# A change to a kernel

A Trainium2 kernel in raw Bass. Each change is traced through the code before it is run; then its result is given, and at the end why.

## The inputs

From the reference program:

~~~python
kernel_name = 'mk_macaron_d4_jaxref_r8_e5b5d1'
~~~

The reference program's inputs, by name, type and shape:

~~~text
L0_attn_hidden_states: float32 [1, 1024, 256]
L0_attn_Wq: float32 [128, 256]
L0_attn_Wk: float32 [32, 256]
L0_attn_Wv: float32 [32, 256]
L0_attn_Wo: float32 [256, 128]
L0_attn_v_emb0: float32 [128]
L0_attn_v_emb1: float32 [128]
L0_attn_tau: float32 []
L0_ffn_wq_gate: int32 [704, 256]
L0_ffn_s_gate: float32 [704]
L0_ffn_wq_up: int32 [704, 256]
L0_ffn_s_up: float32 [704]
L0_ffn_wq_down: int32 [256, 704]
L0_ffn_s_down: float32 [256]
L1_attn_A_log: float32 [256, 16]
L1_attn_x_proj_w: float32 [32, 256]
L1_attn_x_proj_b: float32 [32]
L1_attn_dt_proj_w: float32 [256, 256]
L1_attn_dt_proj_b: float32 [256]
L1_attn_out_proj_w: float32 [256, 256]
L1_attn_out_proj_b: float32 [256]
L1_ffn_w_router: float32 [256, 16]
L1_ffn_we1: float32 [16, 256, 128]
L1_ffn_we3: float32 [16, 256, 128]
L1_ffn_we2: float32 [16, 128, 256]
L1_ffn_ws1: float32 [256, 512]
L1_ffn_ws3: float32 [256, 512]
L1_ffn_ws2: float32 [512, 256]
L2_attn_Wq: float32 [192, 256]
L2_attn_Wk: float32 [192, 256]
L2_attn_Wv: float32 [384, 256]
L2_attn_Wb: float32 [6, 256]
L2_attn_Wa: float32 [6, 256]
L2_attn_A_log: float32 [6]
L2_attn_dt_bias: float32 [6]
L2_attn_conv_wq: float32 [192, 4]
L2_attn_conv_wk: float32 [192, 4]
L2_attn_conv_wv: float32 [384, 4]
L2_attn_Wg: float32 [384, 256]
L2_attn_norm_w: float32 [64]
L2_attn_Wo: float32 [256, 384]
L2_ffn_ln_w: float32 [256]
L2_ffn_ff_ln_w: float32 [256]
L2_ffn_wq: float32 [256, 2048]
L2_ffn_wk: float32 [256, 512]
L2_ffn_wv: float32 [256, 512]
L2_ffn_wo: float32 [2048, 256]
L2_ffn_wg: float32 [256, 16]
L2_ffn_w1: float32 [16, 256, 256]
L2_ffn_w3: float32 [16, 256, 256]
L2_ffn_w2: float32 [16, 256, 256]
L3_attn_A_l: float32 [32, 32]
L3_attn_r_l: float32 [1]
L3_attn_B_l: float32 [32, 32]
L3_attn_C_l: float32 [32, 32]
L3_ffn_Wr: float32 [256, 8]
L3_ffn_Wg: float32 [8, 256, 256]
L3_ffn_Wu: float32 [8, 256, 256]
L3_ffn_Wd: float32 [8, 256, 256]
~~~

## The kernel

This version passes the check below. Parts that the changes do not touch are left out, as marked.

~~~python
from contextlib import ExitStack
import concourse.bass as bass
import numpy as np
from concourse import mybir
F32 = mybir.dt.float32
F32R = mybir.dt.float32r
BF16 = mybir.dt.bfloat16
I32 = mybir.dt.int32
ALU = mybir.AluOpType
ACT = mybir.ActivationFunctionType
AX = mybir.AxisListType
P = 128
T = 1024
D = 256
NT = T // P
KD = D // P
HALF = 512
NH = T // HALF
# ... lines 19 to 22 left out
class Core:
    def __init__(self, nc, dram):
        self.nc, self.dram = nc, dram
        self.n = 0
        self.used = []
# ... lines 28 to 38 left out
class Stage:
    def __init__(self, core):
        self.nc, self.core = core.nc, core
        core.n += 1
        self.tag = f"_{core.n}"
        self.stack = ExitStack()
        self.sems = []
    def sb(self, name, shape, dt=F32):
        return self.stack.enter_context(self.nc.sbuf_tensor(name + self.tag, shape, dt))
    def ps(self, name, shape):
        return self.stack.enter_context(self.nc.psum_tensor(name + self.tag, shape, F32))
    def sem(self, name):
        s = self.nc.alloc_semaphore(name + self.tag)
        self.sems.append(s)
        return s
# ... lines 54 to 56 left out
        core = self.core
# ... lines 58 to 61 left out
def chain(engine, semaphore, start=0):
# ... lines 63 to 91 left out
class Norm:
    def __init__(self, s, core, kind, weight=None):
        nc = core.nc
        self.nc, self.core, self.kind = nc, core, kind
        self.base = core.acc if kind == "rms" else core.x
        self.rows = s.sb("rows", [P, NT, D]) if kind == "both" else core.xn
        self.stats = s.sb("stats", [P, NT, 6])
        self.mv = s.sb("mean_var", [P, NT, 2])
        self.sq = s.sb("mean_square", [P, NT])
        self.std = s.sb("std", [P, 2, NT])
        self.rstd = s.sb("rstd", [P, 2, NT])
        self.shift = s.sb("minus_mean", [P, 2, NT])
        (self.step, self.var_ready, self.std_ready, self.shift_ready, self.even_rows, self.odd_rows,
         self.turned) = (s.sem(n) for n in (
             "norm_step", "var_ready", "std_ready", "shift_ready", "even_rows_ready", "odd_rows_ready", "rows_turned"))
        self.weight = weight
        if weight is not None:
            self.wcol = s.sb("wcol", [P, KD])
            self.w_loaded = s.sem("norm_weight_loaded")
# ... lines 111 to 192 left out
def layernorm(core, kind="plain", weight=None):
# ... lines 194 to 196 left out
    psT = s.ps("psT", [P, NH, KD, HALF])
# ... lines 198 to 230 left out
class Router:
    def __init__(self, s, core, name, experts, top, gain, rest=0, rest_gain=0.0):
        self.nc, self.core = core.nc, core
        self.name, self.experts, self.top, self.gain, self.rest, self.rest_gain = name, experts, top, gain, rest, rest_gain
        self.wr = s.sb("w_router", [P, KD, experts])
        self.w = [s.sb(f"w_router_part{m}", [P, KD, experts], F32R) for m in range(2)]
        self.lg = s.sb("logits", [P, NT, experts])
        self.top8 = s.sb("top8", [P, NT, 8])
        self.key8 = s.sb("key8", [P, NT, 8])
        self.cut = s.sb("cut", [P, NT, experts])
        self.kept = s.sb("kept", [P, NT, experts])
        self.ex = s.sb("exps", [P, NT, experts])
        self.den = s.sb("den", [P, NT])
        self.rden = s.sb("rden", [P, NT])
        self.lgT = s.sb("logitsT", [32, T])
        self.gT = s.sb("gatesT", [32, T])
        self.restrow = s.sb("rest_rows", [max(rest, 1), T])
        (self.loaded, self.rounded, self.split, self.lgT_ps, self.lgT_sb, self.logits, self.rel, self.exps, self.gates, self.gT_ps, self.gT_sb,
         self.stored, self.step, self.rest_set, self.rest_stored) = (s.sem(n) for n in (
             "router_loaded", "router_rounded", "router_split", "logitsT_psum", "logitsT_sbuf", "logits_ready", "shifted_ready", "exps_ready",
             "gates_ready", "gatesT_psum", "gatesT_sbuf", "gates_stored", "route_step", "rest_set", "rest_stored"))
# ... lines 252 to 332 left out
def norm_ffn(core, weights, chunks, gates_per_pair, routing=None, kind="plain", norm_weight=None):
# ... lines 334 to 339 left out
    W = 3 * D
# ... lines 341 to 377 left out
    with s.block() as block:
# ... lines 379 to 551 left out
        def _(dve):
# ... lines 553 to 555 left out
            for half in range(NH):
                for k in range(KD):
                    dve.wait_ge(x_round, 2 * half + k + 1)
                    first_part = xr[0][:, k, cols(half)].bitcast(F32)
# ... lines 560 to 620 left out
def l3_attention(core):
# ... lines 622 to 626 left out
    mask = s.sb("mask", [P, KD, D])
    uw = s.sb("uw", [R, 2, D])
    att = s.sb("att", [P, KD, D])
    xatt = s.sb("xatt", [R, D])
    add = s.sb("add", [P, NT, D])
# ... lines 632 to 639 left out
    with s.block() as block:
        @block.sync
        def _(sp):
            for sb, name, sem in zip((mats, rcol, mask), ("l3_abc", "l3_r", "l3_mask"), loads):
# ... lines 644 to 664 left out
        def _(act):
            act.wait_ge(uw_ps, 1)
            nc.scalar.activation(uw[:], psU[:], ACT.Copy).then_inc(uw_sb, 1)
# ... lines 668 to 670 left out
            nc.scalar.activation(xatt[:], psZ[0:R, 0, :], ACT.Copy).then_inc(xatt_sb, 1)
        @block.vector
        def _(dve):
# ... lines 674 to 676 left out
            nc.vector.tensor_tensor(att[:], att[:], mask[:], ALU.mult).then_inc(att_ready, 1)
# ... lines 678 to 688 left out
def l1_scan(core):
    nc, s = core.nc, Stage(core)
    x, xnT, ident = core.x, core.xnT, core.ident
    N = 16
    UNITS = 2 * N
# ... lines 694 to 724 left out
    whole = lambda ap: ap.rearrange("p h n -> p (h n)")
    with s.block() as block:
# ... lines 727 to 743 left out
        def _(pe):
# ... lines 745 to 760 left out
            for u in range(UNITS):
                pe.wait_ge(hc_done, u + 1)
                for half in range(NH):
                    add = nc.tensor.matmul(psY[:, u % 2, half, :], ident[:],
                                           hc[:, u % 2, half * HALF:(half + 1) * HALF],
                                           start=u < 2, stop=u >= UNITS - 2)
                add.then_inc(y_added, 1)
# ... lines 768 to 776 left out
        def _(act):
# ... lines 778 to 808 left out
            for c in range(KD):
                for half in range(NH):
                    nc.scalar.activation(yT[:, c, half * HALF:(half + 1) * HALF], psY[:, c, half, :],
                                         ACT.Copy).then_inc(y_sb, 1)
        @block.gpsimd
        def _(pool):
            pool.wait_ge(loads["l1_bout"], 16)
            nc.gpsimd.tensor_tensor(x[:], x[:], outb[:].unsqueeze(1).to_broadcast([P, NT, D]), ALU.add).then_inc(biased, 1)
# ... lines 817 to 825 left out
        def _(dve):
            dve.wait_ge(aexp, 1)
            nc.vector.tensor_scalar(nega[:], nega[:], -1.0, None, ALU.mult).then_inc(nega_done, 1)
            for c in range(KD):
                dve.wait_ge(ln_done, c + 1)
                nc.vector.tensor_tensor(dt[:, c, :], za[:, c, :], zr[:, c, :], ALU.add).then_inc(dt_done, 1)
# ... lines 832 to 843 left out
            for u in range(UNITS):
# ... lines 845 to 851 left out
                nc.vector.tensor_tensor_scan(hs[:, c, :], whole(psP[:, c, :, :]), dbx[:, c, :], 0.0, ALU.mult,
                                             ALU.add).then_inc(scan_done, 1)
            dve.wait_ge(biased, 1)
            xb = x[:, :, :].rearrange("p (b t) d -> p b (t d)", b=4)
            for b in range(4):
                dve.wait_ge(out_ps, b + 1)
                nc.vector.tensor_tensor(xb[:, b, :], psP[:, b // 2, b % 2, :], xb[:, b, :], ALU.add)
    s.close()
class GroupAttention:
# ... lines 861 to 867 stand in the diff
        self.k0 = [s.sb(f"first_keys_part{m}", [P, 2 * P], F32R) for m in range(2)]
        self.v = s.sb("v_parts", [P, NT, P], F32R)
        self.p = s.sb("probs", [P, 4, T])
        self.pT = [s.sb(f"probsT_part{m}", [P, self.PLACES, 4, P], F32R) for m in range(2)]
        self.shift = s.sb("o_second", [dv, HALF])
        self.negmax = s.sb("neg_max", [P, self.UNITS])
        self.rowsum = s.sb("row_sum", [P, self.UNITS])
        self.rinv = s.sb("row_inverse", [P, self.UNITS])
# ... lines 876 to 904 stand in the diff
        nc = self.nc
        nc.vector.tensor_copy(self.ident16[:], self.ident[:])
        nc.vector.tensor_copy(self.mask16[:], self.mask[:]).then_inc(self.const16, 1)
        dve.sem_inc(self.kept, 1)
    def run(self, engine, groups, start, step):
# ... lines 910 to 912 left out
        with engine.Fori(0, groups - 1) as g:
            for s in range(self.UNITS):
                step(g, s, False)
        for s in range(self.UNITS):
# ... lines 917 to 922 stand in the diff
            if not self.exists(n, last):
                return
# ... lines 925 to 940 left out
        def turn(g, n, last):
            if not self.exists(n, last):
# ... lines 943 to 982 stand in the diff
        nc = self.nc
        def exp(g, n, last):
            if not self.exists(n, last):
                return
# ... lines 987 to 993 stand in the diff
                                 accum_out=self.rowsum[:, at:at + 1]).then_inc(self.exped, 1)
        def step(g, s, last):
            if s % 4 == 3 and s > 0:
                act.wait_ge(self.valued, NT * g + s // 4 + 1)
                act.wait_ge(self.kept, NT * g + s // 4 + 1)
                nc.scalar.activation(self.shift[:], self.psO[64:64 + self.dv, :], ACT.Copy).then_inc(self.shifted, 1)
            exp(g, s + 7, last)
# ... lines 1001 to 1018 stand in the diff
            if self.exists(n, last):
                pool.wait_ge(self.inverted, self.UNITS * g + n + 1)
                w, at = self.blocks(n) * P, n % self.UNITS
                self.nc.gpsimd.tensor_tensor(self.p[:, n % 4, 0:w], self.p[:, n % 4, 0:w],
                                             self.rinv[:, at:at + 1].to_broadcast([P, w]),
                                             ALU.mult).then_inc(self.scaled, 1)
            self.hooks.pool_step(pool, g, s, last)
        self.run(pool, groups, lambda: None, step)
    def dve(self, dve, groups):
        nc = self.nc
        def maximum(g, n, last):
# ... lines 1030 to 1032 left out
            scores, at = self.psS[:, n % 2, :, :].rearrange("p b w -> p (b w)"), n % self.UNITS
            nc.vector.tensor_reduce(self.negmax[:, at:at + 1], scores[:, 0:self.blocks(n) * P], AX.X, ALU.max,
# ... lines 1035 to 1038 left out
        def step(g, s, last):
            n = s + 6
            if self.exists(n, last):
                dve.wait_ge(self.exped, self.UNITS * g + n + 1)
                at = n % self.UNITS
                nc.vector.reciprocal(self.rinv[:, at:at + 1], self.rowsum[:, at:at + 1]).then_inc(self.inverted, 1)
            maximum(g, s + 8, last)
            if s % 4 == 3 and s > 0:
                dve.wait_ge(self.shifted, NT * g + s // 4 + 1)
                for half in range(2):
                    pick = lambda ap: ap.rearrange("p (k h w) -> p k h w", h=2, w=P)[:, :, half, :]
                    done = self.hooks.keep(dve, g, self.tile(s), half, pick(self.psO[0:self.dv, :]),
                                           pick(self.shift[:]))
                done.then_inc(self.kept, 1)
# ... lines 1053 to 1066 stand in the diff
        pass
    def pe_step(self, pe, g, s, last):
        pass
    def act_step(self, act, g, s, last):
        pass
    def pool_step(self, pool, g, s, last):
        pass
    def dve_step(self, dve, g, s, last):
        pass
class Splits(Hooks):
# ... lines 1077 to 1080 left out
    def setup(self, s, nc, att, v_all, dv):
        self.nc, self.att, self.v_all, self.dv = nc, att, v_all, dv
# ... lines 1083 to 1085 left out
        to, n = g + n // 32, n % 32
# ... lines 1087 to 1106 left out
    def round_values(self, to, blocks):
        self.nc.gpsimd.tensor_copy(self.att.v[:, blocks, 0:self.dv],
                                   self.v_all[:, blocks, bass.ds(to * self.dv, self.dv)]).then_inc(self.v_round, 1)
# ... lines 1110 to 1132 left out
        if last or s not in self.ROUND_AT:
# ... lines 1134 to 1139 left out
    def pool_step(self, pool, g, s, last):
# ... lines 1141 to 1144 left out
        if s == 28:
            pool.wait_ge(self.att.valued, NT * g + 7)
            self.round_values(g + 1, slice(1, NT))
        if s == 31:
            pool.wait_ge(self.att.valued, NT * g + 8)
# ... lines 1150 to 1158 left out
            self.split_values(dve, g + 1, 1, slice(0, 1))
class L2Hooks(Splits):
    PROJECT = (1, 3, 5, 7, 10, 13)
# ... lines 1162 to 1167 stand in the diff
        nc = core.nc
        self.core, self.hT, self.acc = core, core.xnT, core.acc
        self.rope = s.sb("rope", [P, 2, T])
        self.wp = s.sb("w_group", [P, KD * (D + P)])
        self.wo = s.sb("w_o_group", [P, KD, D])
        self.oT = s.sb("oT", [P, KD, P])
        self.rot = s.sb("rotated", [P, 2, 2, HALF])
# ... lines 1175 to 1188 stand in the diff
                return kind, j
        return None, None
    def unit(self, u):
        pair, half = self.PIECES[u]
        return 0 if pair is None else pair + 1, half
# ... lines 1194 to 1207 stand in the diff
    def multiply(self, out, in_, u, r):
# ... lines 1209 to 1219 stand in the diff
    def copy_raw(self, act, to, u, bank):
        if u >= 2 or not isinstance(to, int):
            act.wait_ge(self.rotated, self.UNITS * to + u - 1)
        self.nc.scalar.activation(self.raw[:, u % 2, :], bank, ACT.Copy).then_inc(self.raw_done, 1)
    def swap_halves(self, sp, to, u):
        sp.wait_ge(self.raw_done, self.UNITS * to + u + 1)
# ... lines 1226 to 1228 left out
    def add(self, pool, to, u):
        pool.wait_ge(self.rotated, self.UNITS * to + u + 1)
        self.nc.gpsimd.tensor_tensor(self.whole[:, self.slot(u), :], self.rot[:, u % 2, 0, :], self.rot[:, u % 2, 1, :],
                                     ALU.add).then_inc(self.whole_done, 1)
# ... lines 1233 to 1242 left out
    def round_piece(self, to, i):
        if self.is_keys(i):
            first, _, whole = self.key_parts(i)
# ... lines 1246 to 1253 left out
    def split_piece(self, engine, to, i):
        if self.is_keys(i):
            first, second, whole = self.key_parts(i)
            e = self.nc.vector if i == 1 else self.nc.gpsimd
            return e.tensor_tensor(second, whole, first.bitcast(F32), ALU.subtract)
        pair, half = self.PIECES[i]
        cols = slice(half * HALF, (half + 1) * HALF)
        for m in range(2):
            rows, other = slice(64 * m, 64 * m + 64), slice(64 - 64 * m, 128 - 64 * m)
            if m:
                engine.wait_ge(self.part_split, 4 * to + 2 * (1 - half) + pair + 1)
            done = self.nc.gpsimd.tensor_tensor(self.att.q[other, 2 * pair + m, cols],
                                                self.whole[rows, 2 + 2 * pair + half, :],
                                                self.att.q[rows, 2 * pair + m, cols].bitcast(F32), ALU.subtract)
            if m == 0:
                done.then_inc(self.part_split, 1)
        return done
# ... lines 1271 to 1281 stand in the diff
            last = self.nc.tensor.matmul(self.late_banks[t % 2], self.hT[:, k, t * P:(t + 1) * P], self.wv[:, k, :],
                                         start=k == 0, stop=k == KD - 1)
        last.then_inc(self.v_ps, 1)
# ... lines 1285 to 1319 stand in the diff
        super().pool_step(pool, g, s, last)
        if s == -2:
            pool.wait_ge(self.v_sb, NT)
            self.round_values(0, slice(1, NT))
            self.round_values(0, slice(0, 1))
    def dve_step(self, dve, g, s, last):
        super().dve_step(dve, g, s, last)
        self.last = last
        if s == -1:
            self.split_values(dve, 0, 0, slice(1, NT))
            self.split_values(dve, 0, 1, slice(0, 1))
        if s in self.SWAPPED_AT and not last:
            self.rotate_swapped(dve, g + 1, self.SWAPPED_AT[s])
# ... lines 1333 to 1345 stand in the diff
    G, DV = 8, 64
# ... lines 1347 to 1353 stand in the diff
    psS = att.psS
# ... lines 1355 to 1361 stand in the diff
        def _(sp):
            def load(to, tile, name, sem):
                sp.dma_start(tile[:], core.dram[name][to]).then_inc(sem, 16)
            norm.load(sp)
            load(0, hooks.wp, "l2_wgroup", hooks.wp_loaded)
            sp.dma_start(hooks.rope[:], core.dram["l2_rope"]).then_inc(rope_loaded, 16)
            sp.dma_start(att_mask[:], core.dram["l2_mask"]).then_inc(mask_loaded, 16)
            sp.dma_start(wv[:], core.dram["l2_wv"]).then_inc(wv_loaded, 16)
            load(0, hooks.wo, "l2_wo", hooks.wo_loaded)
            for u in range(hooks.UNITS):
                hooks.swap_halves(sp, 0, u)
            load(1, hooks.wp, "l2_wgroup", hooks.wp_loaded)
            with sp.Fori(0, G - 2) as g:
# ... lines 1375 to 1385 stand in the diff
            norm.pool(pool)
            for u in range(3):
                hooks.add(pool, 0, u)
            hooks.pool_split(pool, 0, 0, lambda: None)
            hooks.add(pool, 0, 3)
            hooks.pool_split(pool, 0, 2, lambda: pool.wait_ge(hooks.whole_done, 4))
            for u in (4, 5):
                hooks.add(pool, 0, u)
            for i in (3, 4, 5, hooks.FIRST_KEYS):
                hooks.pool_split(pool, 0, i, lambda: pool.wait_ge(hooks.whole_done, 6))
            att.pool(pool, G)
        @block.tensor
        def _(pe):
            norm.pe(pe, lambda half, k: psS[:, half, k, :])
            pe.wait_ge(hooks.wp_loaded, 16)
            for u in range(hooks.UNITS):
# ... lines 1402 to 1408 stand in the diff
            pe.wait_ge(att.const16, 1)
            att.pe(pe, G)
# ... lines 1411 to 1417 stand in the diff
                hooks.round_piece(0, i).then_inc(hooks.rounded, 1)
            norm.act(act)
            act.wait_ge(norm.w_loaded, 16)
            for half in range(NH):
                act.wait_ge(norm.turned, half + 1)
                nc.scalar.activation(hT[:, 0, half * HALF:(half + 1) * HALF], psS[:, half, 0, :], ACT.Copy,
# ... lines 1424 to 1431 left out
            for t in range(3):
                hooks.copy_values(act, t)
                round_piece(3 + t)
            round_piece(hooks.FIRST_KEYS)
            att.act(act, G)
        @block.vector
        def _(dve):
            norm.dve(dve)
            dve.wait_ge(norm.w_loaded, 16)
            for half in range(NH):
                dve.wait_ge(norm.turned, half + 1)
                nc.vector.tensor_scalar(hT[:, 1, half * HALF:(half + 1) * HALF], psS[:, half, 1, :],
                                        norm.wcol[:, 1:2], None, ALU.mult).then_inc(odd_ready, 1)
            dve.wait_ge(mask_loaded, 16)
# ... lines 1446 to 1458 stand in the diff
class L0Hooks(Splits):
    def __init__(self, core, s, rows):
        self.qs = s.sb("q_whole", [P, 4, T])
        self.ks = s.sb("k_whole", [P, T])
        self.oG = s.sb("o_group", [rows, 4, T])
        self.q_loaded = [s.sem(f"q_loaded{i}") for i in range(8)]
        self.k_loaded = [s.sem(f"k_loaded{i}") for i in range(2)]
        self.stored = s.sem("o_stored_plus_one")
    def whole_ready(self, act, to):
        for sem in self.k_loaded + self.q_loaded:
# ... lines 1469 to 1478 left out
    def round_piece(self, to, i):
        first, _, whole = self.parts(i)
        return self.nc.scalar.activation(first, whole, ACT.Copy)
    def split_piece(self, engine, to, i):
        first, second, whole = self.parts(i)
        if i < self.FIRST_KEYS and self.PIECES[i][0] is not None:
            first, whole = first[64:P], whole[64:P]
        e = self.nc.vector if i == 1 else self.nc.gpsimd
        return e.tensor_tensor(second, whole, first.bitcast(F32), ALU.subtract)
    def keep(self, dve, g, tile, half, first, second):
        if half == 0 and tile == GroupAttention.ORDER[0]:
            dve.wait_ge(self.stored, 16 * g + 16)
        out = self.oG[:].rearrange("p (k h) t -> p k h t", h=2)[:, :, half, tile * P:(tile + 1) * P]
        return self.nc.vector.tensor_tensor(out, first, second, ALU.add)
def l0_attention(core):
    nc, s = core.nc, Stage(core)
    x, xnT, ident = core.x, core.xnT, core.ident
    G, NB, W, H = 4, 8, 4, 16
    HN = H * NB
    KV = G * NB
# ... lines 1499 to 1505 stand in the diff
    wk = s.sb("w_k", [P, KD, KV])
    wv = s.sb("w_v", [P, KD, KV])
    wo = s.sb("w_o", [P, D])
# ... lines 1509 to 1517 left out
    oT = s.sb("oT", [HN, T])
    hooks.setup(s, nc, att, v_all, NB)
# ... lines 1520 to 1527 left out
    q_ps, q_tanh, q_scaled, k_ps, k_tanh, v_ps, v_sb = (s.sem(n) for n in (
# ... lines 1529 to 1536 left out
    with s.block() as block:
        @block.sync
        def _(sp):
# ... lines 1540 to 1551 left out
            for i in range(8):
                at = 64 * (i % 2) + F
                sp.dma_start(qs[at:at + 1, i // 2, :], irow[:]).then_inc(i_loaded[i], 16)
            sp.wait_ge(k_tanh, NH)
            for w in range(W):
                late = W - 1 - w
                sp.dma_start(k_rows[w, :, late:T], kT[:, 0:T - late]).then_inc(k_stored[w], 16)
            sp.wait_ge(q_scaled, 1)
            for w in range(W):
                late = W - 1 - w
                sp.dma_start(q_rows[w, :, late:T], qT[:, 0:T - late]).then_inc(q_stored[w], 16)
# ... lines 1563 to 1568 left out
            def load_queries(g):
                for i in range(8):
                    at = 64 * (i % 2)
                    sp.dma_start(qs[at:at + F, i // 2, :],
                                 q_rows[:, bass.ds((4 * g + i // 2) * NB, NB), :]).then_inc(q_loaded[i], 16)
            def load_keys(g):
                for i in range(2):
                    sp.dma_start(ks[64 * i:64 * i + F, :], k_rows[:, bass.ds(g * NB, NB), :]).then_inc(k_loaded[i], 16)
# ... lines 1577 to 1588 left out
            sp.wait_ge(stored, 16 * G + 16)
            sp.dma_start(oT[:], core.o_rows.rearrange("h p t -> (h p) t")).then_inc(oT_loaded, 16)
        @block.gpsimd
        def _(pool):
# ... lines 1593 to 1598 left out
            pool.wait_ge(v_sb, NT)
# ... lines 1600 to 1602 left out
        def _(pe):
# ... lines 1604 to 1622 left out
            last.then_inc(v_ps, 1)
            pe.wait_ge(v_sb, NT)
# ... lines 1625 to 1634 left out
        def _(act):
# ... lines 1636 to 1644 left out
            act.wait_ge(v_ps, 1)
            act.wait_ge(v_zero, 1)
            for t in range(NT):
                rows = P if t < NT - 1 else P - 1
                nc.scalar.activation(v_all[0:rows, t, :], att.psO[0:rows, t * KV:(t + 1) * KV], ACT.Sigmoid,
                                     scale=itau[0:rows, 0:1]).then_inc(v_sb, 1)
# ... lines 1651 to 1657 left out
        def _(dve):
# ... lines 1659 to 1672 left out
            nc.vector.memset(oT[:, 0:1], 0.0).then_inc(mixed, 1)
            dve.wait_ge(mixed, 1)
            nc.vector.tensor_scalar(o_neg[:], oT[:], -1.0, 1.0, ALU.mult, ALU.add).then_inc(mixed, 1)
# ... lines 1676 to 1678 left out
            nc.vector.scalar_tensor_tensor(oT[:], oT[:], emb[:, 1:2], o_neg[:], ALU.mult,
                                           ALU.add).then_inc(mixed, 1)
# ... lines 1681 to 1685 left out
class Delta:
    H, DK, DV = 6, 32, 64
    QK = 2 * H * DK
    V = H * DV
    CH = QK + V
    CT = CH // P
    def __init__(self, core):
        self.memory = s = Stage(core)
        H = self.H
        self.nat = s.sb("qkv", [P, NT, self.CH])
        self.beta = s.sb("beta", [P, NT, H])
        self.g = s.sb("log_decay", [P, NT, H])
        self.eg = s.sb("decay_from_start", [P, NT, H])
        self.ek = s.sb("decay_to_end", [P, NT, H])
        self.ec = s.sb("decay_of_chunk", [P, NT, H])
        self.tri = s.sb("triangles", [P, 3, P])
        self.o = s.sb("o", [P, NT, self.V])
def l2_delta_inputs(core, d):
    nc, s = core.nc, Stage(core)
    xnT, ident = core.xnT, core.ident
    H, DK, CT = d.H, d.DK, d.CT
# ... lines 1707 to 1723 left out
    ps = s.ps("ps", [P, 4, HALF])
    psT = s.ps("psT", [P, 2, HALF])
# ... lines 1726 to 1729 left out
    pad_set, const_set, proj, raw_done, conv_step, conv_done, silu_done, turned, nat_done = (s.sem(n) for n in (
# ... lines 1731 to 1737 left out
    with s.block() as block:
# ... lines 1739 to 1749 left out
        def _(pe):
            pe.wait_ge(ld["l2_wqkv"], 16)
            def project(c):
                for half in range(NH):
                    if c >= 2:
                        pe.wait_ge(raw_done, 2 * c + half - 3)
                    for k in range(KD):
                        last = nc.tensor.matmul(ps[:, c % 2 * 2 + half, :], w[:, k, c * P:(c + 1) * P],
                                                xnT[:, k, half * HALF:(half + 1) * HALF],
                                                start=k == 0, stop=k == KD - 1)
                    last.then_inc(proj, 1)
            def turn(c):
                pe.wait_ge(silu_done, c + 1)
                for half in range(NH):
# ... lines 1764 to 1769 left out
                    last.then_inc(turned, 1)
# ... lines 1771 to 1790 left out
        def _(act):
            def evacuate(c):
                if c >= 2:
                    act.wait_ge(conv_done, c - 1)
                for half in range(NH):
                    act.wait_ge(proj, 2 * c + half + 1)
                    nc.scalar.activation(raw[:, c % 2, K - 1 + half * HALF:K - 1 + (half + 1) * HALF],
                                         ps[:, c % 2 * 2 + half, :], ACT.Copy).then_inc(raw_done, 1)
# ... lines 1799 to 1801 left out
            for c in range(CT):
# ... lines 1803 to 1805 left out
                if c >= 2:
                    act.wait_ge(turned, 2 * c - 2)
# ... lines 1808 to 1823 left out
        def _(dve):
# ... lines 1825 to 1827 left out
            def convolve(c):
                dve.wait_ge(raw_done, 2 * c + 2)
# ... lines 1830 to 1839 left out
            def keep(c):
                for half in range(NH):
                    dve.wait_ge(turned, 2 * c + half + 1)
# ... lines 1843 to 1875 left out
def l2_delta_chunks(core, d):
    nc, s = core.nc, Stage(core)
    ident = core.ident
    H, DK, DV, QK = d.H, d.DK, d.DV, d.QK
# ... lines 1880 to 1897 left out
    S = s.sb("state", [DK, H, DV])
# ... lines 1899 to 1902 left out
    ps = s.ps("ps", [P, 8, HALF])
# ... lines 1904 to 2194 left out
def l2_delta_output(core, d):
    nc, s = core.nc, Stage(core)
    x, xnT, ident = core.x, core.xnT, core.ident
    H, DV, V = d.H, d.DV, d.V
    VT = V // P
    wg = s.sb("w_gate", [P, KD, V])
    wo = s.sb("w_out", [P, VT, D])
# ... lines 2202 to 2205 left out
    oT = s.sb("oT", [P, VT, T])
    ps = s.ps("ps", [P, 4, HALF])
    psT = s.ps("psT", [P, 4, HALF])
    ld = {n: s.sem(n + "_loaded") for n in ("l2_wg", "l2_norm_w", "l2_dwo")}
    gate_ps, gate_sb, step, ms_done, sqrt_done, gated, turned, oT_sb, out_ps = (s.sem(n) for n in (
# ... lines 2211 to 2284 left out
    core = Core(nc, dram)
# ... lines 2286 to 2288 left out
        core.x = sb("x_residual", [P, NT, D])
        core.xn = sb("xn", [P, NT, D])
        core.acc = sb("acc", [P, NT, D])
        core.xnT = sb("xnT", [P, KD, T])
        core.ident = sb("ident", [P, P])
        core.eps = sb("eps", [P, 2])
        core.gates = nc.dram_tensor("gate_rows", (20, T), F32, kind="Internal").ap()
        core.q_steps = nc.dram_tensor("q_steps", (4, P, T), F32, kind="Internal").ap()
        core.k_steps = nc.dram_tensor("k_steps", (4, 32, T), F32, kind="Internal").ap()
        core.o_rows = nc.dram_tensor("o_rows", (16, 8, T), F32, kind="Internal").ap()
        core.bc_rows = nc.dram_tensor("bc_rows", (32, T), F32, kind="Internal").ap()
# ... lines 2300 to 2327 left out
def ffn_chunks(w1, w3, w2):
    chunks = w1.shape[1] // P
# ... lines 2330 to 2341 left out
def layouts(a):
# ... lines 2343 to 2370 left out
    groups = []
# ... lines 2372 to 2374 left out
        groups.append(np.concatenate([c for w in (wq, wk) for c in cols(w)], axis=1))
# ... lines 2376 to 2405 left out
    mask = np.ones((P, KD, D), np.float32)
# ... lines 2407 to 2409 left out
def kernel(**inputs):
# ... lines 2411 to 2413 left out
    dram = {name: nc.dram_tensor(f"in_{name}", a.shape, mybir.dt.from_np(a.dtype), kind="ExternalInput").ap()
            for name, a in arrays.items()}
    dram["out"] = nc.dram_tensor("out", (T, D), F32, kind="ExternalOutput").ap()
# ... lines 2417 to 2419 left out
~~~

## The check

Each version is built for the chip and then run in the instruction-level simulator with its race detector on. The run must end, and the outputs must be finite and agree with the reference within bounds. A version can fail by a data race, a semaphore race, a deadlock, NaN or inf, wrong values, a read of memory that it has not written, or a refusal by the build. The simulator fills memory that was never written with NaN and refuses most reads of bytes that still belong to an earlier tile. The race detector takes semaphore waits and drains, with what follows from them, as order. Queue order serves between TensorE's matmuls and transposes, except in the row-tile case below; on another engine it does not order a compute instruction's write after an earlier compute instruction's read, whatever the distance. It also counts as data races, when nothing orders them, two engines on one PSUM bank and 32-partition quadrant, reads included; two matmuls from different row tiles of one tiling mode into one bank and quadrant; and two Pool instructions in which different Q7 cores both read or both write the same 16 partitions, the cores being counted from each operand's start partition. A wait on an engine's compute instruction covers its earlier compute instructions. Most reads of SBUF or PSUM bytes last written under another tensor's name are refused, padding included.

## Change 1, to the kernel above

~~~diff
--- before.py
+++ after.py
@@ -861,7 +861,8 @@
     UNITS = 4 * NT
     ORDER = (4, 3, 5, 2, 6, 1, 7, 0)
     PLACES = 10
-    def __init__(self, s, nc, ident, dv, mask, hooks):
+    BANKS = 3
+    def __init__(self, s, nc, ident, dv, mask, hooks, groups):
         self.nc, self.ident, self.dv, self.mask, self.hooks = nc, ident, dv, mask, hooks
         self.q = s.sb("q_parts", [P, 4, T], F32R)
         self.k = [s.sb(f"k_part{m}", [P, T], F32R) for m in range(2)]
@@ -876,29 +877,47 @@
         self.ident16 = s.sb("ident_bf16", [P, P], BF16)
         self.mask16 = s.sb("mask_bf16", [P, P], BF16)
         self.psS = s.ps("psS", [P, 2, 2, HALF])
-        self.psT = s.ps("psT", [P, 2, HALF])
+        self.psT = s.ps("psT", [P, self.BANKS, HALF])
         self.psO = s.ps("psO", [P, HALF])
         (self.const16, self.scored, self.maxed, self.exped, self.inverted, self.scaled, self.valued, self.shifted,
          self.kept) = (s.sem(n) for n in (
              "bf16_constants", "scores_done", "max_done", "exp_done", "inverse_done", "probs_scaled", "pv_done",
              "o_second_done", "o_done_plus_one"))
-        self.turned = [s.sem(f"transposed{b}") for b in range(2)]
-        self.first = [s.sem(f"first_part{b}") for b in range(2)]
-        self.emptied = [s.sem(f"second_part{b}") for b in range(2)]
-        self.listed = []
-        chunk = 0
-        for n in range(self.UNITS):
-            k = -(-self.blocks(n) // 4)
-            self.listed.append(list(range(chunk, chunk + k)))
-            chunk += k
-        self.per_group, self.per_bank = chunk, chunk // 2
-        assert chunk % 2 == 0
+        self.filled = [s.sem(f"bank{b}_filled") for b in range(self.BANKS)]
+        self.first = [s.sem(f"bank{b}_first_part") for b in range(self.BANKS)]
+        self.emptied = [s.sem(f"bank{b}_emptied") for b in range(self.BANKS)]
+        self.groups = groups
+        self.uses = []
+        for at in range(-4, self.UNITS - 4):
+            self.uses += [("chunk", at + 4, j) for j in range(-(-self.blocks(at + 4) // 4))]
+            self.uses += [(kind, at % self.UNITS, 0) for s_, kind, _ in hooks.JOBS if s_ == at % self.UNITS]
+        self.uses += [None] * (-len(self.uses) % self.BANKS)
     def tile(self, n):
         return self.ORDER[n // 4 % NT]
     def blocks(self, n):
         return self.tile(n) + 1
     def chunks(self, n):
-        return [c + self.per_group * (n // self.UNITS) for c in self.listed[n % self.UNITS]]
+        return [(n // self.UNITS, self.uses.index(("chunk", n % self.UNITS, j))) for j in range(-(-self.blocks(n) // 4))]
+    def job_use(self, s):
+        return (1 if s >= self.UNITS - 4 else 0), next(i for i, u in enumerate(self.uses) if u and u[0] != "chunk" and u[1] == s)
+    def counted(self, at, bank, kinds, first, last):
+        late = self.UNITS - 4
+        return sum(u is not None and i % self.BANKS == bank and u[0] in kinds and not (last and u[0] == "project")
+                   and not (first and u[0] != "chunk" and u[1] >= late) for i, u in enumerate(self.uses[:at]))
+    def before(self, g, use, last, kinds=("chunk", "project", "output")):
+        ahead, at = use
+        bank, period = at % self.BANKS, g + ahead
+        if isinstance(period, int) and period == 0:
+            return self.counted(at, bank, kinds, True, last)
+        whole = self.counted(len(self.uses), bank, kinds, False, False)
+        if isinstance(period, int) and period == self.groups:
+            done = whole * (period - 2) + self.counted(len(self.uses), bank, kinds, False, True)
+            kinds = tuple(k for k in kinds if k != "chunk")
+        else:
+            done = whole * (period - 1)
+        return done + self.counted(len(self.uses), bank, kinds, True, False) + self.counted(at, bank, kinds, False, last)
+    def bank(self, use):
+        return use[1] % self.BANKS
     def place(self, quad):
         return 0 if quad % 2 else self.PLACES - self.blocks(4 * quad)
     def constants(self, dve):
@@ -917,6 +936,10 @@
             step(groups - 1, s, True)
     def exists(self, n, last):
         return 0 <= n and not (last and n >= self.UNITS)
+    def wait_empty(self, pe, g, use, last):
+        n = self.before(g, use, last)
+        if not isinstance(n, int) or n > 0:
+            pe.wait_ge(self.emptied[self.bank(use)], n)
     def pe(self, pe, groups):
         nc = self.nc
         def scores(g, n, last):
@@ -943,40 +966,40 @@
                 return
             pe.wait_ge(self.scaled, self.UNITS * g + n + 1)
             for j, c in enumerate(self.chunks(n)):
-                if c >= 2:
-                    pe.wait_ge(self.emptied[c % 2], self.per_bank * g + c // 2)
+                self.hooks.before_turn(pe, g, c)
+                self.wait_empty(pe, g, c, last)
                 for b in range(4 * j, min(self.blocks(n), 4 * j + 4)):
-                    done = nc.tensor.transpose(self.psT[:, c % 2, (b % 4) * P:(b % 4 + 1) * P],
+                    done = nc.tensor.transpose(self.psT[:, self.bank(c), (b % 4) * P:(b % 4 + 1) * P],
                                                self.p[:, n % 4, b * P:(b + 1) * P], self.ident[:])
-                done.then_inc(self.turned[c % 2], 1)
-        def values(g, s):
+                done.then_inc(self.filled[self.bank(c)], 1)
+        def values(g, s, last):
             quad, r = s // 4, s % 4
             if s < 0 or r == 3:
                 return
             blocks = self.blocks(s)
             lo, hi = r * blocks // 3, (r + 1) * blocks // 3
             if lo == 0 and hi > 0:
-                done = self.chunks(4 * quad + 3)[-1]
-                for c in (done - 1, done):
-                    pe.wait_ge(self.emptied[c % 2], self.per_bank * g + c // 2 + 1)
+                latest = {self.bank(c): c for n in range(4 * quad, 4 * quad + 4) for c in self.chunks(n)}
+                for bank, c in latest.items():
+                    pe.wait_ge(self.emptied[bank], self.before(g, c, last) + 1)
                 pe.wait_ge(self.kept, NT * g + quad + 1)
             for i in range(lo, hi):
                 b = blocks - 1 - i
                 self.hooks.before_values(pe, g, quad, b)
                 for m in range(2):
-                    last = nc.tensor.matmul(
+                    done = nc.tensor.matmul(
                         self.psO[:], self.v[:, b, :],
                         self.pT[m][:, self.place(quad) + b, :, :].rearrange("p h w -> p (h w)"),
                         start=i == 0 and m == 0, stop=i == blocks - 1 and m == 1)
             if r == 2:
-                last.then_inc(self.valued, 1)
+                done.then_inc(self.valued, 1)
         def start():
             scores(0, 0, False)
             scores(0, 1, False)
         def step(g, s, last):
             scores(g, s + 8, last)
             turn(g, s + 4, last)
-            values(g, s)
+            values(g, s, last)
             self.hooks.pe_step(pe, g, s, last)
         self.run(pe, groups, start, step)
     def act(self, act, groups):
@@ -987,7 +1010,7 @@
             act.wait_ge(self.maxed, self.UNITS * g + n + 1)
             if n >= 4:
                 c = self.chunks(n - 4)[-1]
-                act.wait_ge(self.turned[c % 2], self.per_bank * g + c // 2 + 1)
+                act.wait_ge(self.filled[self.bank(c)], self.before(g, c, last) + 1)
             w, at = self.blocks(n) * P, n % self.UNITS
             scores = self.psS[:, n % 2, :, :].rearrange("p b w -> p (b w)")
             nc.scalar.activation(self.p[:, n % 4, 0:w], scores[:, 0:w], ACT.Exp, bias=self.negmax[:, at:at + 1],
@@ -1001,18 +1024,18 @@
             n = s + 4
             if self.exists(n, last):
                 for j, c in enumerate(self.chunks(n)):
-                    act.wait_ge(self.turned[c % 2], self.per_bank * g + c // 2 + 1)
+                    act.wait_ge(self.filled[self.bank(c)], self.before(g, c, last) + 1)
                     if n >= 8:
                         act.wait_ge(self.valued, NT * g + n // 4 - 1)
                     out, in_ = self.piece(0, n, j, c)
-                    nc.scalar.activation(out, in_, ACT.Copy).then_inc(self.first[c % 2], 1)
+                    nc.scalar.activation(out, in_, ACT.Copy).then_inc(self.first[self.bank(c)], 1)
             self.hooks.act_step(act, g, s, last)
         self.run(act, groups, lambda: exp(0, 0, False), step)
     def piece(self, m, n, j, c):
         b, e = 4 * j, min(self.blocks(n), 4 * j + 4)
         at = self.place(n // 4)
         return (self.pT[m][:, at + b:at + e, n % 4, :],
-                self.psT[:, c % 2, 0:(e - b) * P].rearrange("p (b w) -> p b w", w=P))
+                self.psT[:, self.bank(c), 0:(e - b) * P].rearrange("p (b w) -> p b w", w=P))
     def pool(self, pool, groups):
         def step(g, s, last):
             n = s + 6
@@ -1053,14 +1076,17 @@
             n = s + 4
             if self.exists(n, last):
                 for j, c in enumerate(self.chunks(n)):
-                    dve.wait_ge(self.first[c % 2], self.per_bank * g + c // 2 + 1)
+                    dve.wait_ge(self.first[self.bank(c)], self.before(g, c, last, ("chunk",)) + 1)
                     out, in_ = self.piece(1, n, j, c)
                     first, _ = self.piece(0, n, j, c)
                     nc.vector.tensor_tensor(out, in_, first.bitcast(F32), ALU.subtract).then_inc(
-                        self.emptied[c % 2], 1)
+                        self.emptied[self.bank(c)], 1)
             self.hooks.dve_step(dve, g, s, last)
         self.run(dve, groups, start, step)
 class Hooks:
+    JOBS = ()
+    def before_turn(self, pe, g, use):
+        pass
     def before_scores(self, pe, g, n):
         pass
     def before_values(self, pe, g, quad, b):
@@ -1162,6 +1188,7 @@
     OUTPUT = (4, 8, 12, 16, 20, 24, 28, 31)
     JOBS = sorted([(s, "project", u) for u, s in enumerate(PROJECT)] + [(s, "output", q) for q, s in enumerate(OUTPUT)])
     UNITS = len(PROJECT)
+    VALUES_AT = {-6: (3, 4), -5: (5, 6), -4: (7,)}
     SWAPPED_AT = {s + 2: u for u, s in enumerate(PROJECT)}
     ADD_AT = {s + 3: u for u, s in enumerate(PROJECT)}
     def __init__(self, core, s):
@@ -1175,14 +1202,16 @@
         self.raw = s.sb("qk_raw", [P, 2, HALF])
         self.swap = s.sb("qk_swapped", [P, 2, HALF])
         self.whole = s.sb("qk_whole", [P, 6, HALF])
-        self.share = s.ps("share", [P, HALF])
-        (self.wp_loaded, self.wo_loaded, self.share_ps, self.share_read, self.raw_done, self.rotated,
+        (self.wp_loaded, self.wo_loaded, self.first_ps, self.first_read, self.raw_done, self.rotated,
          self.whole_done) = (s.sem(n) for n in (
-             "w_group_loaded", "w_o_loaded", "share_psum", "share_read", "raw_copied", "rotated", "qk_whole_done"))
+             "w_group_loaded", "w_o_loaded", "first_projections_psum", "first_projections_read", "raw_copied",
+             "rotated", "qk_whole_done"))
         self.swap_loaded = [s.sem(f"swap_loaded{i}") for i in range(2)]
-    def jobs_before(self, g, s, last):
-        jobs = [j for j in self.JOBS if not last or j[1] == "output"]
-        return self.UNITS + len(self.JOBS) * g + sum(j[0] < s for j in jobs)
+    def share(self, s):
+        return self.att.psT[:, self.att.bank(self.att.job_use(s)), :]
+    def wait_filled(self, engine, g, s, last):
+        use = self.att.job_use(s)
+        engine.wait_ge(self.att.filled[self.att.bank(use)], self.att.before(g, use, last) + 1)
     def job(self, s, last):
         for at, kind, j in self.JOBS:
             if at == s and not (last and kind == "project"):
@@ -1194,14 +1223,14 @@
     def slot(self, u):
         which, half = self.unit(u)
         return 2 * which + half
-    def project(self, u, out):
+    def project(self, u, out, done_sem):
         which, half = self.unit(u)
         at, step = (KD * D, P) if which == 0 else ((which - 1) * P, D)
         for k in range(KD):
             w = at + k * step
             done = self.nc.tensor.matmul(out, self.wp[:, w:w + P], self.hT[:, k, half * HALF:(half + 1) * HALF],
                                          start=k == 0, stop=k == KD - 1)
-        done.then_inc(self.share_ps, 1)
+        done.then_inc(done_sem, 1)
     def table(self, u, r):
         half = self.unit(u)[1]
         return self.rope[:, r, half * HALF:(half + 1) * HALF]
@@ -1209,11 +1238,11 @@
         if self.unit(u)[0] == 0:
             return self.nc.vector.tensor_tensor(out, in_, self.table(u, r), ALU.mult)
         return self.nc.vector.scalar_tensor_tensor(out, in_, 0.125, self.table(u, r), ALU.mult, ALU.mult)
-    def rotate(self, dve, to, u, bank):
+    def rotate(self, dve, to, u, bank, read_sem):
         if u >= 2 or not isinstance(to, int):
             dve.wait_ge(self.whole_done, self.UNITS * to + u - 1)
         dve.wait_ge(self.raw_done, self.UNITS * to + u + 1)
-        self.multiply(self.rot[:, u % 2, 0, :], bank, u, 0).then_inc(self.share_read, 1)
+        self.multiply(self.rot[:, u % 2, 0, :], bank, u, 0).then_inc(read_sem, 1)
     def rotate_swapped(self, dve, to, u):
         dve.wait_ge(self.swap_loaded[u % 2], 64 * (self.UNITS // 2 * to + u // 2 + 1))
         self.multiply(self.rot[:, u % 2, 1, :], self.swap[:, u % 2, :], u, 1).then_inc(self.rotated, 1)
@@ -1271,11 +1300,14 @@
     def keep(self, dve, g, tile, half, first, second):
         if half == 0:
             q = GroupAttention.ORDER.index(tile)
-            dve.wait_ge(self.share_ps, self.jobs_before(g, self.OUTPUT[q - 1] + 1 if q else 0, self.last))
+            if q:
+                self.wait_filled(dve, g, self.OUTPUT[q - 1], self.last)
+            elif not isinstance(g, int) or g:
+                self.wait_filled(dve, g - 1, self.OUTPUT[-1], False)
         return self.nc.vector.tensor_tensor(self.oT[64 * half:64 * half + 64, :, :], first, second, ALU.add)
     def project_values(self, pe, t):
         if t < 2:
-            pe.wait_ge(self.share_read, self.UNITS - 1 + t)
+            pe.wait_ge(self.first_read, self.UNITS - 1 + t)
         else:
             pe.wait_ge(self.v_sb, t - 1)
         for k in range(KD):
@@ -1285,35 +1317,41 @@
     def copy_values(self, act, t):
         act.wait_ge(self.v_ps, t + 1)
         self.nc.scalar.activation(self.v_all[:, t, :], self.late_banks[t % 2], ACT.Copy).then_inc(self.v_sb, 1)
+    def before_turn(self, pe, g, use):
+        last_bank = self.att.bank(use) == self.att.BANKS - 1
+        if last_bank and isinstance(g, int) and g + use[0] == 0 and self.att.before(g, use, False) == 0:
+            pe.wait_ge(self.v_sb, NT - 1)
     def pe_step(self, pe, g, s, last):
-        if -6 <= s < -1:
-            self.project_values(pe, s + 9)
+        for t in self.VALUES_AT.get(s, ()):
+            self.project_values(pe, t)
         if s == -1:
             pe.wait_ge(self.v_sb, NT)
         kind, j = self.job(s, last)
         if kind is None or s < 0:
             return
-        pe.wait_ge(self.share_read, self.jobs_before(g, s, last))
+        use = self.att.job_use(s)
+        filled = self.att.filled[self.att.bank(use)]
+        self.att.wait_empty(pe, g, use, last)
         if kind == "project":
             if j == 0:
                 pe.wait_ge(self.wp_loaded, 16 * g + 32)
-            self.project(j, self.share[:])
+            self.project(j, self.share(s), filled)
             return
         if j == 0:
             pe.wait_ge(self.wo_loaded, 16 * g + 16)
         pe.wait_ge(self.att.kept, NT * g + j + 2)
         for k in range(KD):
-            done = self.nc.tensor.matmul(self.share[:, 0:D], self.oT[:, k, :], self.wo[:, k, :], start=k == 0,
+            done = self.nc.tensor.matmul(self.share(s)[:, 0:D], self.oT[:, k, :], self.wo[:, k, :], start=k == 0,
                                          stop=k == KD - 1)
-        done.then_inc(self.share_ps, 1)
+        done.then_inc(filled, 1)
     def act_step(self, act, g, s, last):
         super().act_step(act, g, s, last)
-        if -6 <= s < -1:
-            self.copy_values(act, s + 9)
+        for t in self.VALUES_AT.get(s, ()):
+            self.copy_values(act, t)
         kind, u = self.job(s, last)
         if kind == "project" and s >= 0:
-            act.wait_ge(self.share_ps, self.jobs_before(g, s, last) + 1)
-            self.copy_raw(act, g + 1, u, self.share[:])
+            self.wait_filled(act, g, s, last)
+            self.copy_raw(act, g + 1, u, self.share(s))
     def pool_step(self, pool, g, s, last):
         if s in self.ADD_AT and not last:
             self.add(pool, g + 1, self.ADD_AT[s])
@@ -1333,13 +1371,14 @@
         kind, j = self.job(s, last)
         if kind is None or s < 0:
             return
+        emptied = self.att.emptied[self.att.bank(self.att.job_use(s))]
         if kind == "project":
-            self.rotate(dve, g + 1, j, self.share[:])
+            self.rotate(dve, g + 1, j, self.share(s), emptied)
             return
-        dve.wait_ge(self.share_ps, self.jobs_before(g, s, last) + 1)
+        self.wait_filled(dve, g, s, last)
         t = GroupAttention.ORDER[j]
-        self.nc.vector.tensor_tensor(self.acc[:, t, :], self.share[:, 0:D], self.acc[:, t, :],
-                                     ALU.add).then_inc(self.share_read, 1)
+        self.nc.vector.tensor_tensor(self.acc[:, t, :], self.share(s)[:, 0:D], self.acc[:, t, :],
+                                     ALU.add).then_inc(emptied, 1)
 def l2_attention(core):
     nc, s = core.nc, Stage(core)
     x, hT, acc, ident = core.x, core.xnT, core.acc, core.ident
@@ -1347,7 +1386,7 @@
     norm = Norm(s, core, "both", "l2_ln_w")
     att_mask = s.sb("causal_mask", [P, P])
     hooks = L2Hooks(core, s)
-    att = GroupAttention(s, nc, ident, DV, att_mask, hooks)
+    att = GroupAttention(s, nc, ident, DV, att_mask, hooks, G)
     wv = s.sb("w_v", [P, KD, G * DV])
     v_all = s.sb("v_all", [P, NT, G * DV])
     hooks.setup(s, nc, att, v_all, DV)
@@ -1355,7 +1394,7 @@
     mask_loaded, rope_loaded, wv_loaded, v_ps, v_sb = (s.sem(n) for n in (
         "mask_loaded", "rope_loaded", "w_v_loaded", "v_psum", "v_sbuf"))
     even_ready, odd_ready = s.sem("hT_even_ready"), s.sem("hT_odd_ready")
-    hooks.late_banks, hooks.wv, hooks.v_ps, hooks.v_sb = (hooks.share[:], att.psO[:]), wv, v_ps, v_sb
+    hooks.late_banks, hooks.wv, hooks.v_ps, hooks.v_sb = (att.psT[:, att.BANKS - 1, :], att.psO[:]), wv, v_ps, v_sb
     unit_banks = [psS[:, u // 2, u % 2, :] for u in range(4)] + list(hooks.late_banks)
     with s.block() as block:
         @block.sync
@@ -1375,11 +1414,11 @@
                 for u in range(hooks.UNITS):
                     hooks.swap_halves(sp, g + 1, u)
                 load(g + 2, hooks.wp, "l2_wgroup", hooks.wp_loaded)
-                sp.wait_ge(hooks.share_ps, hooks.jobs_before(g + 1, 0, False))
+                hooks.wait_filled(sp, g, hooks.OUTPUT[-1], False)
                 load(g + 1, hooks.wo, "l2_wo", hooks.wo_loaded)
             for u in range(hooks.UNITS):
                 hooks.swap_halves(sp, G - 1, u)
-            sp.wait_ge(hooks.share_ps, hooks.jobs_before(G - 1, 0, True))
+            hooks.wait_filled(sp, G - 2, hooks.OUTPUT[-1], False)
             load(G - 1, hooks.wo, "l2_wo", hooks.wo_loaded)
         @block.gpsimd
         def _(pool):
@@ -1402,7 +1441,7 @@
                 if u == 0:
                     pe.wait_ge(even_ready, NH)
                     pe.wait_ge(odd_ready, NH)
-                hooks.project(u, unit_banks[u])
+                hooks.project(u, unit_banks[u], hooks.first_ps)
             pe.wait_ge(wv_loaded, 16)
             for t in range(3):
                 hooks.project_values(pe, t)
@@ -1411,7 +1450,7 @@
         @block.scalar
         def _(act):
             def raw(u):
-                act.wait_ge(hooks.share_ps, u + 1)
+                act.wait_ge(hooks.first_ps, u + 1)
                 hooks.copy_raw(act, 0, u, unit_banks[u])
             def round_piece(i):
                 act.wait_ge(hooks.whole_done, min(i, hooks.UNITS - 1) + 1)
@@ -1446,13 +1485,12 @@
             att.constants(dve)
             dve.wait_ge(rope_loaded, 16)
             for u in range(hooks.UNITS):
-                hooks.rotate(dve, 0, u, unit_banks[u])
+                hooks.rotate(dve, 0, u, unit_banks[u], hooks.first_read)
                 if u:
                     hooks.rotate_swapped(dve, 0, u - 1)
             hooks.split_first_keys(dve, 0)
             hooks.rotate_swapped(dve, 0, hooks.UNITS - 1)
             att.dve(dve, G)
-            dve.wait_ge(hooks.share_read, hooks.jobs_before(G - 1, T, True))
             nc.vector.scalar_tensor_tensor(x[:].rearrange("p t d -> p (t d)"), acc[:].rearrange("p t d -> p (t d)"),
                                            0.5, x[:].rearrange("p t d -> p (t d)"), ALU.mult, ALU.add)
     s.close()
@@ -1499,7 +1537,7 @@
     att_mask = s.sb("causal_mask", [P, P])
     F = NB * W
     hooks = L0Hooks(core, s, NB)
-    att = GroupAttention(s, nc, ident, NB, att_mask, hooks)
+    att = GroupAttention(s, nc, ident, NB, att_mask, hooks, G)
     qs, ks, oG, q_loaded, k_loaded, stored = (
         hooks.qs, hooks.ks, hooks.oG, hooks.q_loaded, hooks.k_loaded, hooks.stored)
     wq = s.sb("w_q", [P, KD, HN])
~~~

### Trace

1. Hunks in diff order.
- `GroupAttention.__init__`: `BANKS = 3`, new `groups` argument. `psT` goes from 2 to 3 banks; semaphores `filled`, `first`, `emptied` per bank; list `uses`.
- New helpers: `chunks` (now a pair), `job_use`, `counted`, `before`, `bank`, `wait_empty`.
- `pe`, `act`, `piece`, `dve`: bank and wait values come from `bank(c)` and `before(...)`.
- `Hooks`: default `JOBS` and `before_turn`.
- `L2Hooks`: bank `share` removed, `share(s)` lies in `psT`; `VALUES_AT`; `wait_filled`; `first_ps`/`first_read` for the opening projections; `keep`, `pe_step`, `act_step`, `dve_step` rewired.
- `l2_attention`: `late_banks` uses `psT` bank 2; sp waits changed; the last dve wait on `share_read` removed.
- `l0_attention`: passes `G`.

2. PSUM space. L2 holds `psS` 4 + `psT` 3 + `psO` 1 = 8 banks, as before with `share`. L0 goes from 7 to 8 printed banks; any further PSUM tensor would be in left-out lines. Nothing printed exceeds 8.

3. The list `uses`. Blocks per quad are 5,4,6,3,7,2,8,1, so chunks per unit are 2,1,2,1,2,1,2,1, giving 48 chunks. L0 has 48 entries and no jobs. L2 adds 6 + 8 jobs = 62, padded to 63, or 21 places per bank. Indices: unit 0 at 0,1; job 28 at 2; unit 1 at 3,4; unit 2 at 5,6; unit 3 at 7,8; job 31 at 9; unit 4 at 10; unit 5 at 11; job 1 at 12; and so on up to unit 31 at 61 and None at 62. PE issues `turn(g, s + 4, last)` and then `pe_step`, and DVE does its pieces and then `dve_step`, so both increment in list order.

4. Opening values. Even `t` uses `psT` bank 2. The first real bank 2 use in period 0 is index 5 (unit 2, s = -2), since job 28 is skipped there. `before` is then `counted(5, ..., True, ...)` = 0, so `before_turn` waits `v_sb` ≥ 7, which covers t = 6. t = 7 goes to `psO` and is covered by `pe.wait_ge(self.v_sb, NT)` at s = -1. VALUES_AT gives 3..7 once each and in order on both engines. Closed.

5. Does the loop value of `before` hold at g = 0, a loop variable? Period 0 gives whole·(-1) + first-period count + `counted(at)`. For index 8 (bank 2): -20 + 19 + 2 = 1, and only index 5 preceded it. Correct. `keep` with g-1 and job 31: bank 0 gives 3 - 1 + 1 = 3, and indices 0, 3, 6 have filled exactly 3. Correct.

6. Middle trip and L0. For period p the terms are whole·(p-1), plus period 0, plus the part before `at`. The `first` counts use `("chunk",)` throughout, matching ACT increments on chunks only. In values, `latest` keeps each bank's latest chunk, and waiting on its `emptied` covers earlier ones. Project banks are released by `rotate`, after `raw_done`, so the ACT read is covered too. These close.

7. Last group: g = 7 as an int, `last` True. Jobs at s = 28 and s = 31 have `ahead` = 1, so period = 8 = `self.groups`. The branch runs `done = whole * (period - 2) + self.counted(len(self.uses), bank, kinds, False, True)`, then `kinds = tuple(k for k in kinds if k != "chunk")`. The return statement follows: `done + self.counted(len(self.uses), bank, kinds, True, False) + ...`. Does the period 0 term still count its chunks? It uses the reduced `kinds`, so it does not. Only the final `counted(at, ...)` needed that reduction.

8. Real numbers for job 28, index 2, bank 2. Non-chunk entries of bank 2 are at indices 2, 26, 35, 38, 44, 50 (jobs 28, 7, 12, 13, 16, 20); 62 is None. Chunks number 21 - 6 - 1 = 14, and whole = 20. True fills before the use: period 0 gives 19, periods 1 to 6 give 120, period 7 without its two projections (jobs 7 and 13) gives 18; total 157. The wait should be 158. The code computes 120 + 18 + 5 + 0 = 143, so `wait_filled` waits for 144, short by the 14 chunks of period 0.

9. Does something else hold the DVE? At s = 28 it runs `self.wait_filled(dve, g, s, last)` and then reads `self.share(s)[:, 0:D]`, bank 2. It has already handled unit 29's chunk at index 59, the 157th fill, in step 25, so 144 is met at once. PE writes the bank only after `self.att.kept` ≥ 56 + 6 + 2 = 64, raised by the keep at DVE step 27. So the matmuls follow that keep, yet no later DVE wait before the read depends on their `filled` increment. In step 28 `maximum`, the pieces and reciprocals are out of range, and the keep clause needs s % 4 == 3. The DVE read of `psT` bank 2 and the PE write of the same bank and quadrants are unordered. The Trainium skill's PSUM page says two engines on one bank and quadrant at once collide.

10. The PE side at job 28: `wait_empty` asks `emptied[2]` ≥ 143 where 157 is due. Earlier DVE work before `kept` = 64 covers that one in fact. `keep` of quad 7 waits for the same low 144 before overwriting `oT`, which job 28's matmuls read: a second unordered pair. Job 31 in bank 0 loses its 16 period-0 chunks likewise, so its read is equally loose, and stale sums would reach `acc`.

11. Removed dve wait. The tail `scalar_tensor_tensor` reads all of `acc` right after the DVE add of job 31 wrote `acc[:, 0, :]`; the old `share_read` wait ordered this and nothing printed replaces it. The VectorE page states that a same-engine read after write is not made safe by the DRAIN. This is another unordered pair, later in time.

12. The sp waits: job 31 with `G - 2` has period 7, not 8, so the ordinary branch is used and the count is whole. Closed. No wait is too high, so no deadlock appears; the low values are met by earlier increments of one producer in order.

13. Weighing. The earliest certain fault is the last group's output job at s = 28: DVE reads `psT` bank 2 with a wait 14 too low while PE writes it. The stale values are a consequence, met after the race report. The `oT` overwrite, job 31 and the tail read of `acc` follow, all of the same kind. The forecast is a data race.

Verdict before the run: it fails with a data race (chance of passing: 3 in 100).

### Result

The version failed with a data race.

~~~text
PsumBankConflict: PSUM bank conflict (core 0): PE WRITE(psT_10) and the earlier DVE READ(psT_10) both use PSUM bank 6, partitions 0-31, and nothing orders them: the earlier instruction is DVE instruction #2375 and engine PE is only synchronized with DVE instructions through #2373.
Prior Instruction I-11609 : DVE TensorTensor wait:S[bank2_filled_10]>=144 out=[dt.float32@acc_set+1792:[[2048, 128], [1, 256]]] in=[dt.float32@psT_10_set+1024:[[1536, 128], [1, 256]], dt.float32@acc_set+1792:[[2048, 128], [1, 256]]] op=AluOpType.add  update:S[bank2_emptied_10]++1
Current Instruction I-9854 :  PE Matmult wait:S[o_done_plus_one_10]>=64 out=[dt.float32@psT_10_set+1024:[[1536, 128], [1, 256]]] in=[dt.float32@w_o_group_10_set:[[512, 128], [1, 256]], dt.float32@oT_10_set:[[256, 128], [1, 128]]] start_tensor_calc=True stop_tensor_calc=False tile_size=(128, 128) tile_position=(0, 0) 
~~~

## Trying a fix

Steps 7 to 9 found it: the message's `bank2_filled_10` wait of 144 on the DVE read should be 158, and the PE `Matmult`'s `o_done_plus_one_10` wait of 64 cannot order that read. The period 0 term needs the full `kinds`. Step 11's missing tail wait is restored too.

~~~diff
--- before.py
+++ after.py
@@ -911,4 +911,5 @@
             return self.counted(at, bank, kinds, True, last)
         whole = self.counted(len(self.uses), bank, kinds, False, False)
+        opening = self.counted(len(self.uses), bank, kinds, True, False)
         if isinstance(period, int) and period == self.groups:
             done = whole * (period - 2) + self.counted(len(self.uses), bank, kinds, False, True)
@@ -916,5 +917,5 @@
         else:
             done = whole * (period - 1)
-        return done + self.counted(len(self.uses), bank, kinds, True, False) + self.counted(at, bank, kinds, False, last)
+        return done + opening + self.counted(at, bank, kinds, False, last)
     def bank(self, use):
         return use[1] % self.BANKS
@@ -1492,4 +1493,6 @@
             hooks.rotate_swapped(dve, 0, hooks.UNITS - 1)
             att.dve(dve, G)
+            final_use = att.job_use(hooks.OUTPUT[-1])
+            dve.wait_ge(att.emptied[att.bank(final_use)], att.before(G - 1, final_use, True) + 1)
             nc.vector.scalar_tensor_tensor(x[:].rearrange("p t d -> p (t d)"), acc[:].rearrange("p t d -> p (t d)"),
                                            0.5, x[:].rearrange("p t d -> p (t d)"), ALU.mult, ALU.add)
~~~

Job 28 now waits for 120 + 18 + 19 + 0 + 1 = 158 fills, and PE first for 157 empties, all made by DVE step 25, so no deadlock follows. Job 31 and the keep of quad 7 use the same corrected count. The tail waits for job 31's own increment, the last on bank 0, which also covers job 28. No memory is added. The left-out L0 code on three banks is the main remaining risk. Chance of passing: 88 in 100.

The patched version passed the check.

The pass confirms the corrected counts and the whole program with them; the patched version was not run on a chip. The patch cures the fault: job 28's DVE read now follows the fill it needs. The three-bank sharing is kept in full, and the one added wait orders a real dependency. The tail wait on `emptied` was not tested alone, so its need is read from the code, not proven by a run.

## Why change 1 failed

The rule is the check's: two engines on one PSUM bank and quadrant must be ordered, reads included. Before the change, job 28's read waited on `share_ps` for a count from `jobs_before(g, s, last) + 1`. That counted only projections and output jobs, so no chunk could drop out of it.

On a chip, the Trainium skill's PSUM page gives `PSUM_COLLISION` and mostly wrong read data for overlapping accesses. Even without overlap, an early read takes old transposed probabilities instead of the projection.

The trace in hindsight. The forecast was right, and steps 7, 8 and 9 decided it.

Two details of step 10 are false. It says "stale sums would reach `acc`"; bank 0's last fill before job 31 is index 60, the chunk of unit 30, so the stale contents are transposed probabilities. It also calls the `oT` overwrite a second unordered pair, and step 13 repeats this. Before that keep, DVE waits for `shifted` ≥ 64. ACT raises it after `valued` ≥ 64, and PE raises that in step 30, after job 28's matmuls. So the overwrite was ordered in spite of the low 144.

The message names only the job 28 pair. Job 31's low wait follows from the same arithmetic, and the patched version's count corrects it. The unordered tail read of `acc` in step 11 was not run alone; the patched version adds `dve.wait_ge(att.emptied[att.bank(final_use)], ...)`. Step 2 left L0's total open to left-out lines, and the pass shows that the build accepts it.

To carry over. When per-bank semaphore counts are computed by a formula with special first and last periods, evaluate the last period's wait in numbers against a hand count of the increments. Check that a filter meant for one term is not applied to the others.
